# A change to a kernel

A Trainium2 kernel in raw Bass. Each change is traced through the code before it is run; then its result is given, and at the end why.

## The inputs

From the reference program:

~~~python
kernel_name = 'mk_gnn_resnorm_d4_gnn_r16_a76f2f'
~~~

The reference program's inputs, by name, type and shape:

~~~text
x: float32 [6250, 256]
src: int32 [100000]
dst: int32 [100000]
edge_attr_128: float32 [100000, 128]
edge_weight: float32 [100000]
L0_gnn_W: float32 [256, 256]
L0_gnn_b: float32 [256]
L1_gnn_W1: float32 [256, 256]
L1_gnn_b1: float32 [256]
L1_gnn_W2: float32 [256, 256]
L1_gnn_b2: float32 [256]
L1_gnn_eps: float32 []
L1_gnn_gamma: float32 [256]
L1_gnn_beta: float32 [256]
L2_gnn_eps: float32 [1]
L2_gnn_W1: float32 [256, 256]
L2_gnn_b1: float32 [256]
L2_gnn_g1: float32 [256]
L2_gnn_be1: float32 [256]
L2_gnn_W2: float32 [256, 256]
L2_gnn_b2: float32 [256]
L2_gnn_g2: float32 [256]
L2_gnn_be2: float32 [256]
L3_gnn_w_W: float32 [256, 256]
L3_gnn_w_b: float32 [256]
L3_gnn_ew_W: float32 [128, 256]
L3_gnn_ew_b: float32 [256]
L3_gnn_a_W: float32 [768, 1]
L3_gnn_a_b: float32 [1]
~~~

## The kernel

This version passes the check below. Parts that the changes do not touch are left out, as marked.

~~~python
from contextlib import ExitStack
import concourse.bass as bass
from concourse import mybir
P = 128
ALU = mybir.AluOpType
ACT = mybir.ActivationFunctionType
F32 = mybir.dt.float32
I32 = mybir.dt.int32
BF16 = mybir.dt.bfloat16
U8 = mybir.dt.uint8
AX_X = mybir.AxisListType.X
N_NODES = 6250
N_EDGES = 100000
D = 256
D_EDGE = 128
KC = D // P
# ... lines 17 to 53 left out
EC = 4
ES = SC * SG // EC
AR = 4
# ... lines 57 to 75 left out
def wait(eng, sem, n):
    if not isinstance(n, int) or n > 0:
        eng.wait_ge(sem, n)
# ... lines 79 to 122 left out
    for i in range(RG3):
        body(i, 0, i)
    with eng.Fori(1, ITERS // RG3) as b:
        for u in range(RG3):
            body(b * RG3 + u, b, u)
    body(ITERS - 1, ITERS // RG3, 0)
def ring_group_3(b, u, k):
    return b, u * RG + k
def edge_piece(eng, n, edge_round):
    first, end = PIECES[n]
    edge_round(first)
    with eng.Fori(first + 1, end - 1) as i:
        edge_round(i)
    edge_round(end - 1, last=True)
def each_batch(body, first=0, end=NB):
    for b in range(first, end):
        body(b, b % 2, min(SB, T - b * SB))
def gnn_program(nc, a, out):
    with ExitStack() as ctx:
        def sb(name, shape, dt=F32):
            return ctx.enter_context(nc.sbuf_tensor(name, shape, dt))
        table = [nc.dram_tensor(f"table{i}", [NPAD, HW if i == 3 else D], F32).ap() for i in range(4)]
        rec_src = nc.dram_tensor("rec_src", [LIST + SPARE, 4], F32).ap()
        rec_dst = nc.dram_tensor("rec_dst", [LIST + SPARE, 2], F32).ap()
        X = sb("X", [P, T, D])
        ACC = sb("ACC", [P, T * D])
        ZT = sb("ZT", [P, T * HW])
        meta_src = sb("meta_src", [P, SLOTS, 4])
        meta_dst = sb("meta_dst", [P, SLOTS3, 2])
        tile_src = sb("tile_src", [P, SUMS + 1], I32)
        tile_dst = sb("tile_dst", [P, SUMS + 1], I32)
        reset = sb("reset", [P, SLOTS3])
        cslot = sb("cslot", [P, SLOTS3])
        sel_x = sb("sel_x", [P, P])
        unit_at = sb("unit_at", [P, 2 * (UC + 1) + UC], I32)
        unit_tile = sb("unit_tile", [P, UC])
        donor = sb("donor", [P, 2, 52], U8)
        W = sb("W", [P, 2 * KC, D])
        bc = sb("bc", [P, 3, D])
        ewW = sb("ewW", [P, D])
        xT = sb("xT", [P, 2, KC, SB * P])
        z1 = sb("z1", [P, SB * D])
        ident = sb("ident", [P, P])
        iota = sb("iota", [P, P])
        ones = sb("ones", [P, P])
        before = sb("before", [P, P])
        bias16 = sb("bias16", [P, 2, D], BF16)
        ones16 = sb("ones16", [P, P], BF16)
        col = sb("col", [P, 24])
        ends = sb("ends", [P, 3, 3, T])
        small = sb("small", [P, 6, T])
# ... lines 174 to 180 stand in the diff
        unordered = sb("unordered", [P, 2])
        seen = sb("seen", [P, 1], I32)
        token = sb("token", [P, 1])
        lane_no = sb("lane_no", [P, 1])
        att = sb("att", [P, 5, G])
        runmax = sb("runmax", [P, 2, 1 + G])
        corr = sb("corr", [P, 2, G])
        rsum = sb("rsum", [P, 2, G])
        ev = sb("ev", [P, G])
        bias = sb("bias", [P, 2, G])
        mv = sb("mv", [P, KC, 8])
        acc3 = ACC[:, :].rearrange("p (t w) -> p t w", w=D)
        accd = acc3[:, :, 0:D]
        ztf = ZT[:, 0:KC * NPAD].rearrange("p (k n) -> p k n", k=KC)
        ht = ZT[:, :].rearrange("p (t w) -> p t w", w=HW)
        o = T * HW - R * HW
        ring = ZT[:, o:].rearrange("p (s w) -> p s w", w=HW)
        o = T * HW - R3 * HW
        ring_3 = ZT[:, o:].rearrange("p (s w) -> p s w", w=HW)
        o = 0
        logit = ZT[:, o:o + G * P].rearrange("p (s e) -> p s e", e=P)
        o += G * P
        probT = ZT[:, o:o + G * P].rearrange("p (s e) -> p s e", e=P)
        assert o + G * P <= T * HW - R3 * HW
        sel = xT[:, :, :, :].rearrange("p q k n -> p q (k n)")[:, :, 0:G * P].rearrange("p b (s e) -> p b s e", e=P)
        other_out = z1[:, :].rearrange("p (q j d) -> p q j d", q=1, j=SB)
        other = z1[:, 0:G * P].rearrange("p (s e) -> p s e", e=P)
        rows_ = ZT[:, 0:15 * COLS].rearrange("p (r c) -> p r c", c=COLS)
        key = [rows_[:, 0].bitcast(I32), rows_[:, 1].bitcast(I32)]
        bucket, pos = rows_[:, 2], rows_[:, 3]
        run = [rows_[:, 4], rows_[:, 5]]
        ibuf = rows_[:, 6].bitcast(I32)
        rec_of = [rows_[:, 7].bitcast(I32), rows_[:, 8].bitcast(I32)]
        pay_src = ZT[:, 9 * COLS:13 * COLS].rearrange("p (c f) -> p c f", f=4)
        pay_dst = ZT[:, 13 * COLS:15 * COLS].rearrange("p (c f) -> p c f", f=2)
        pay = [pay_src, pay_dst]
        mask = ACC[:, 0:T * COLS // 4].bitcast(U8).rearrange("p (b c) -> p b c", b=T)
        o = T * COLS // 4
        attr = ACC[:, o:o + AR * EC * D_EDGE].rearrange("p (b c d) -> p b c d", b=AR, d=D_EDGE)
        assert o + AR * EC * D_EDGE <= T * D
        sidx = z1[:, 0:SG * SC].bitcast(I32).rearrange("p (k c) -> p k c", k=SG)
        spay = z1[:, SG * SC:3 * SG * SC].rearrange("p (k c f) -> p k c f", k=SG, f=2)
        slot_no = reset
        later, giving, of_bin, of_place = [cslot[0:T, i * 64:i * 64 + T] for i in range(4)]
        row_key, row_units = ends[:, 0, 0, :], ends[:, 0, 1, :]
        row_starts, row_whole, row_flag = [ends[:, 1, j, :] for j in range(3)]
        row_filled, row_need, row_line = [ends[:, 2, j, :] for j in range(3)]
        row_from = small[:, 3, :]
        one_hot = cslot[0:T, 0:SLOTS]
        one_hot_3 = cslot[0:T, :]
        cols = att[:, :, :].rearrange("p i g -> p (i g)")
        bins = corr[:, :, :].rearrange("p i g -> p (i g)")
        end_at = ends[:, 0, 2, :].bitcast(I32)
        Xf = X[:, :, :].rearrange("p t d -> p (t d)")
        job_xT = [None, z1[:, 0:2 * D], bc[:, 0:2, :].rearrange("p v d -> p (v d)")]
        job_z = z1[:, 2 * D:4 * D]
        stats = [cslot[:, 0:KC * n * 6].rearrange("p (k b s) -> p k b s", k=KC, b=n) for n in (NJ, NB)]
        b2_left, b2_term = ZT[:, 0:D], ZT[:, D:D + P].bitcast(BF16)
        unit_rows = [ZT[:, 0:(UC + 1) * P * f].rearrange("p (c e f) -> p c e f", e=P, f=f) for f in (4, 2)]
        assert (UC + 1) * P * 4 <= T * HW - R * HW
        flat_src = meta_src[:, :, :].rearrange("p s f -> p (s f)")
        wsum = flat_src[:, 0:SLOTS3 + 1]
        past_3 = flat_src[0:T, 1024:1024 + SLOTS3]
# ... lines 244 to 254 stand in the diff
        meta = [meta_src, meta_dst, meta_src, meta_dst]
        value_3 = tile_dst[:, 0:SLOTS3].bitcast(F32)
        bin_tile = [tile[:, 0:SUMS].rearrange("p (b i) -> p b i", i=BIN + 1) for tile in (tile_src, tile_dst)]
        table_at = [flat_dst[:, 400:400 + SUMS], z1[:, 128:128 + SUMS]]
        def job_norms(n):
            o = 24 if n == 2 else 0
            return ends[:, 1, :, :].rearrange("p i t -> p (i t)")[:, o:o + 24].rearrange("p (j s) -> p j s", j=2)
        def norms(n):
            o = 160 + (2 * SB * 12 if n == 2 else 0)
            return cslot[:, o:o + 2 * SB * 12].rearrange("p (q j s) -> p q j s", q=2, j=SB)
        EWB, A3, B1, L2B1, G1, BE1, L2B2, G2, BE2 = range(0, 18, 2)
        EPS1, EPS2, AB = 18, 19, 20
        ps = ctx.enter_context(nc.psum_tensor("ps", [P, 8, 512], F32))
        psf = ps[:, :, :].rearrange("p b c -> p (b c)")
        lane_x = [ends[:, 0, n, :] for n in range(2)]
        node_no = ps[:, 7, 0:P]
        cross_sum = ps[:, 6, 0:D]
# ... lines 272 to 277 stand in the diff
            return (7 if c == UC else c), 0
        def list_3(c, i):
            n = min(P, SLOTS3 - c * P)
            return ps[:, (0, 1, 2, 3, 6, 7, 0)[c], i * P:i * P + n]
        def slot_done(n, j):
            return n + (2 if j % 2 == 0 and j + 1 < G else 1)
        def att_bank(q):
            return psf[:, (4 + 2 * q) * 512:(4 + 2 * q) * 512 + G * P]
        names = """units_known pads_set list_ready list_in list_psum listed cross_ready lanes_ready chain_psum
          bin_psum bins_ready offset_psum order_known branch_chain past_psum x_head split_chain scat2_ready token2 edge_part split_ready w_ready weighed one_ready
          keys_compared start_psum placed place_psum place_known offsets_3 tables_ready bias_split job_in job_w job_step0 job_step3 acc_zeroed
          scaled mask_part run_done prefix_out ew_psum lin_ready consts
          ident_ready zeroed keys_in x_in fill_in table_in stored weights_in
          cols_in dve_chain counted prefix scanned ranked carried record_ready ends_ready
          endT_psum past_ready tile_ready wT_psum wT_ready xT_psum
          xT_sbuf z_psum z_sbuf y_psum y_used attrT_psum attrT_sbuf ez_psum pay_ready
          idx_token sel_ready summed added eps_ready
          ln_step2 ln_step3 job_step1a job_step1b job_step1c job_step0b job_step3b stats_may act_may rows_done scale_ready acc_scaled bn_in
          bn_var bn_sqrt bn_scale bn_applied back_psum back_used s1_ready h_step h_relu c_psum
          c_ready ht_ready ev_ready ne_ready mask_logit t_psum max_ready bias_ready
          corr_ready probT_ready p_psum"""
        sem = {n: ctx.enter_context(nc.semaphore(n)) for n in names.split()}
        gathered = [ctx.enter_context(nc.semaphore(f"gathered{i}")) for i in range(RG3)]
        scattered = [ctx.enter_context(nc.semaphore(f"scattered{i}")) for i in range(SG)]
        ln_var = [ctx.enter_context(nc.semaphore(f"ln_var{i}")) for i in range(5)]
        ln_ready = [ctx.enter_context(nc.semaphore(f"ln_ready{i}")) for i in range(5)]
        ln_sqrt = [ctx.enter_context(nc.semaphore(f"ln_sqrt{i}")) for i in range(5)]
        fetched = [ctx.enter_context(nc.semaphore(f"fetched{i}")) for i in range(UC + 1)]
        scattered2 = [ctx.enter_context(nc.semaphore(f"scattered2_{i}")) for i in range(SG)]
        attr_in = [ctx.enter_context(nc.semaphore(f"attr_in{i}")) for i in range(AR)]
        TABLE_IN = [16 * (NB + T * i) for i in range(4)]
        ROWS = [0, NJ, 2 * NJ, 2 * NJ + NB]
        WEIGHTS = [80, 160, 192, 256]
        XB = {0: 0, 1: NB, 2: NB + NJ, 3: NB + 2 * NJ}
        XS = {0: 0, 1: 2 * NB, 2: 2 * NB + NJ, 3: 2 * NB + 2 * NJ}
        ZB = {1: 0, 2: NJ, "2b": 2 * NJ}
        YB = {0: 0, 1: NB, 3: NB + NJ}
        JB = {1: 0, 2: NJ}
        ESTEPS = COLS // EC
        KEYS_IN = 7 * 16
        FILL_IN = 4 * 16
        def ring_filled(layer, r, k):
            n = (2 + k) % RG
            return gathered[n], r * (16 * G) + 16 * G * (layer * RING_USES[n] + 1 + (2 + k) // RG)
        def ring_slots_3(e):
            return slice(e % RG3 * G, (e % RG3 + 1) * G)
        def ring_filled_3(b, e):
            n = e % RG3
            return gathered[n], b * (RG * 16 * G) + 16 * G * (3 * RING_USES[n] + e // RG3 + 1)
        def tiles(view, b, nt):
            return view[:, b * SB:b * SB + nt] if isinstance(b, int) else view[:, bass.ds(b * SB, nt)]
        def nodes(b, n):
# ... lines 330 to 355 left out
        def _(sp):
# ... lines 357 to 364 left out
            sp.dma_start(bc[:, 0, :], a["L0_gnn_b"].rearrange("(a d) -> a d", a=1).to_broadcast([P, D])).then_inc(sem["weights_in"], 16)
            sp.dma_start(ewW[:, :], a["L3_gnn_ew_W"]).then_inc(sem["weights_in"], 16)
            aw = a["L3_gnn_a_W"].rearrange("n o -> (n o)")
            sp.dma_start(bc[:, 1, :], aw[2 * D:3 * D].rearrange("(a d) -> a d", a=1).to_broadcast([P, D])).then_inc(sem["weights_in"], 16)
            sp.dma_start(bc[:, 2, :], a["L3_gnn_ew_b"].rearrange("(a d) -> a d", a=1).to_broadcast([P, D])).then_inc(sem["weights_in"], 16)
# ... lines 370 to 373 left out
            with nc.allow_non_contiguous_dma(reason="a few hundred words, once"):
# ... lines 375 to 378 left out
                for c, v in ((EPS1, a["L1_gnn_eps"]), (EPS2, a["L2_gnn_eps"]), (AB, a["L3_gnn_a_b"])):
                    sp.dma_start(col[:, c:c + 1], v.rearrange("(a d) -> a d", a=1).to_broadcast([P, 1])).then_inc(sem["cols_in"], 16)
# ... lines 381 to 391 left out
            def load_attr(i, u0=0, u1=ES):
                for u in range(u0, u1):
                    n = i * ES + u
                    wait(sp, sem["pay_ready"], n - (AR - 1))
                    c = bass.ds(n * EC, EC)
                    sp.dma_start(attr[0:120, u % AR, :, :], rows[0:120, c, :]).then_inc(attr_in[u % AR], 16)
                    sp.dma_start(attr[120:EP, u % AR, :, :], rows[120:EP, c, :]).then_inc(attr_in[u % AR], 16)
            for n, (first, past) in enumerate(PIECES):
                load_attr(first, 0, AR)
                if n > 0:
                    each_batch(store0, ROWS_AT[n - 1], ROWS_AT[n])
                load_attr(first, AR, ES)
# ... lines 404 to 407 left out
            def load_weights(w1, w2, vectors):
# ... lines 409 to 411 left out
                for j, v in enumerate(vectors):
                    sp.dma_start(bc[:, j, :], v.rearrange("(a d) -> a d", a=1).to_broadcast([P, D])).then_inc(sem["weights_in"], 16)
# ... lines 414 to 420 left out
            sp.wait_ge(sem["pay_ready"], ESTEPS)
# ... lines 422 to 448 left out
        def _(pool):
# ... lines 450 to 490 left out
            def scatter_src(c0, c1):
                for c in range(c0, c1):
                    if c % (SC * SG) == 0 and c // (SC * SG) in BLOCKS:
                        pool.wait_ge(sem["record_ready"], BLOCKS.index(c // (SC * SG)) + 1)
                    if c % EC == 0:
                        pool.wait_ge(sem["pay_ready"], c // EC + 1)
# ... lines 497 to 507 left out
            def fetch_list_3():
# ... lines 509 to 513 left out
                for c in range(UC):
# ... lines 515 to 517 left out
                    pool.tensor_tensor(keys, keys, unit_tile[0:n, c:c + 1].to_broadcast([n, P]), ALU.subtract).then_inc(sem["lanes_ready"], 1)
# ... lines 519 to 537 left out
                for s in range(SLOTS3 if layer == 3 else SLOTS):
                    if layer < 2 and s % CH == 0:
                        pool.wait_ge(sem["listed"], layer * UC + s // CH + 1)
                    if layer == 3 and s == 0:
                        pool.wait_ge(sem["listed"], 3 * UC)
                    if s >= depth:
                        used = s - depth
                        pool.wait_ge(sem["summed"], layer * SUMS + (used + 1 if layer == 3 else used + used // BIN + 2))
                    pool.indirect_dma_start(
                        rows[:, s % depth, 0:width], None, table[layer],
                        bass.IndirectOffsetOnAxis(ap=ids[:, s, 0:1].bitcast(I32), axis=0)).then_inc(gathered[s // G % groups], 16)
            pool.wait_ge(sem["fill_in"], FILL_IN)
            scatter_src(0, COLS)
            pool.wait_ge(sem["list_in"], 16)
            with pool.If(read_order(pool) > 0):
                pool.wait_ge(sem["idx_token"], 1)
                pool.tensor_tensor(token[0:1, :], token[0:1, :], token[0:1, :], ALU.add).then_inc(sem["token2"], 1)
                scatter_dst()
                pool.wait_ge(sem["token2"], SITERS * SG + 1)
                for k in range(SG):
                    pool.wait_ge(scattered2[k], 16 * SC * SITERS)
            for k in range(SG):
                pool.wait_ge(scattered[k], 16 * COLS // SG)
            fetch_list(0, rec_src)
            gather(0)
            fetch_list(1, rec_dst)
            gather(1)
            gather(2)
            fetch_list_3()
            split_last_bias()
            gather(3)
        @block.scalar
        def _(act):
            def copy_xT(phase, used, used0):
                def body(b, q, nt):
                    wait(act, sem["xT_psum"], b + (XB[phase] + 1))
                    wait(act, sem[used], b + (used0 - 1))
                    for k in range(KC):
                        nc.scalar.copy(xT[:, q, k, 0:nt * P], ps[:, 2 * q + k, 0:nt * P]).then_inc(sem["xT_sbuf"], 1)
                return body
            act.wait_ge(sem["wT_psum"], 1)
            act.wait_ge(sem["weights_in"], WEIGHTS[0])
            nc.scalar.copy(W[:, KC:2 * KC, :], ps[:, 6, :].rearrange("p (k d) -> p k d", k=KC)).then_inc(sem["wT_ready"], 1)
            def rows0(b, q, nt):
                copy_xT(0, "y_psum", YB[0])(b, q, nt)
                wait(act, sem["y_psum"], b + 1)
                wait(act, sem["table_in"], b * 16)
                nc.scalar.copy(z1[:, 0:nt * D], psf[:, 512 * 4:512 * 4 + nt * D]).then_inc(sem["y_used"], 1)
            act.wait_ge(sem["cols_in"], 16 * 12)
            act.wait_ge(sem["fill_in"], FILL_IN)
            act.wait_ge(sem["ew_psum"], 1)
            nc.scalar.copy(ewT, ps[:, 6, 0:D]).then_inc(sem["lin_ready"], 1)
# ... lines 590 to 596 stand in the diff
                wait(act, sem["ez_psum"], n - 3)
                nc.scalar.copy(attrT[:, u % 4, :], ps[:, u % 2, :]).then_inc(sem["attrT_sbuf"], 1)
            def hand_scatter(i):
                for k in range(SG):
                    wait(act, scattered2[k], i * (16 * SC))
                    c = bass.ds(i * (SG * SC) + k * SC, SC)
                    nc.scalar.copy(sidx[:, k, :], rec_of[1][:, c]).then_inc(sem["scat2_ready"], 1)
                    nc.scalar.copy(spay[:, k, :, 0:2], pay[1][:, c, :]).then_inc(sem["scat2_ready"], 1)
            def edge_round(i, last=False):
                for u in range(ES):
                    if not (last and u == ES - 1):
                        copy_attrT(i * ES + u + 1, u + 1)
            for n, (first, end) in enumerate(PIECES):
                if n > 0:
                    each_batch(rows0, ROWS_AT[n - 1], ROWS_AT[n])
                copy_attrT(first * ES, 0)
                edge_piece(act, n, edge_round)
            with act.If(read_order(act) > 0):
                act.wait_ge(sem["record_ready"], len(BLOCKS))
                act.wait_ge(sem["table_in"], TABLE_IN[0])
                rounds(act, SITERS, hand_scatter)
            def root_job(n):
                def body(j):
                    act.wait_ge(ln_var[n], j + 1)
                    s = job_norms(n)[:, 0:in_job(j), :]
                    nc.scalar.activation(s[:, :, 9], s[:, :, 8], ACT.Sqrt).then_inc(ln_sqrt[n], 1)
                return body
            def normalize_job(n, layer, which):
                def body(j):
                    rows = x_rows(own_tiles(mybir.EngineType.Activation, which, places(j)))
                    act.wait_ge(ln_ready[n], j + 1)
                    act.sem_inc(sem["act_may"], 1)
                    for i, row in enumerate(rows):
                        ins = nc.scalar.activation(row, place(acc3, j, i), ACT.Identity, scale=job_norms(n)[:, i, 10:11],
                                                   bias=job_norms(n)[:, i, 11:12])
                    ins.then_inc(sem["rows_done"], 1)
                    act.wait_ge(sem["rows_done"], j + (ROWS[layer] + 1))
                    act.sem_inc(sem["act_may"], 1)
                    nc.scalar.activation(pair(ACC, j), ones[:, 0:1].to_broadcast([P, in_job(j) * D]), ACT.Copy,
                                         scale=0.0).then_inc(sem["acc_zeroed"], 1)
                return body
            def copy_pair(layer, j):
                n = in_job(j) * P
                act.wait_ge(sem["xT_psum"], j + (XB[layer] + 1))
                wait(act, sem["z_psum"], j + ZB[layer])
                into = job_xT[layer].rearrange("p (k n) -> p k n", k=KC)[:, :, 0:n]
                nc.scalar.copy(into, ps[:, 4, :].rearrange("p (k n) -> p k n", k=KC)[:, :, 0:n]).then_inc(sem["xT_sbuf"], 1)
            def hidden_pair(j):
                n = in_job(j) * P
                act.wait_ge(sem["z_psum"], j + (ZB[1] + 1))
                act.wait_ge(sem["y_psum"], j + YB[1])
                for m in range(KC):
# ... lines 649 to 771 left out
            def exponentials(g, q):
# ... lines 773 to 777 left out
                for j in range(G):
                    nc.scalar.activation(probT[:, j, :], att_bank(q)[:, j * P:(j + 1) * P], ACT.Exp,
                                         bias=bias[:, q, j:j + 1], accum_out=rsum[:, q, j:j + 1]).then_inc(sem["probT_ready"], 1)
            def copy_probs(g, q):
                wait(act, sem["p_psum"], g + 1)
                wait(act, sem["summed"], g * G + (3 * SUMS - G))
                nc.scalar.copy(sel[:, q, :, :].rearrange("p s e -> p (s e)"), att_bank(q)).then_inc(sem["sel_ready"], 1)
# ... lines 785 to 831 left out
        def _(pe):
# ... lines 833 to 839 left out
            def order_tiles(n):
# ... lines 841 to 853 left out
                nc.tensor.matmul(ps[:, 7, 400:400 + T], cols[0:T, 31:32].to_broadcast([T, P]), of_place, start=True, stop=True)
                nc.tensor.matmul(ps[:, 7, 340:340 + T], cols[0:T, 3:4].to_broadcast([T, P]), of_place, start=True,
# ... lines 856 to 864 left out
                for bank, at, val in ((6, 400, bins[0:T, 1:2]), (6, 450, cols[0:T, 17:18]), (7, 400, bins[0:T, 7:8])):
                    nc.tensor.matmul(ps[:, bank, at:at + T], val.to_broadcast([T, P]), ident[0:T, 0:T], start=True, stop=True)
# ... lines 867 to 869 left out
            def order_slots_3():
                pe.wait_ge(sem["offsets_3"], 1)
                for c in range(UC):
                    n = min(P, SLOTS3 - c * P)
                    mm = nc.tensor.matmul(ps[0:n, 7, 480 + 2 * c:482 + 2 * c], one_hot_3[:, c * P:c * P + n], endT[0:T, 0, 2:4],
                                          start=True, stop=True)
                mm.then_inc(sem["offset_psum"], 1)
            def turn_list(n):
                for c in (UC, *range(UC)):
                    pe.wait_ge(fetched[c], 16 * (n + 1))
                    m = T if c == UC else CH
                    bank, at = list_home(n, c)
                    for f in range((4, 2)[n]):
                        mm = nc.tensor.transpose(ps[:, bank, at + f * m:at + (f + 1) * m], unit_rows[n][0:m, c, :, f], ident[0:m, 0:m])
                    mm.then_inc(sem["list_psum"], 1)
            def turn(phase, view):
                def body(b, q, nt):
                    wait(pe, sem["xT_sbuf"], b * 2 + (XS[phase] - 2))
                    src = tiles(view, b, nt)
                    for k in range(KC):
                        for j in range(nt):
                            mm = nc.tensor.transpose(ps[:, 2 * q + k, j * P:(j + 1) * P],
                                                     src[:, j, k * P:(k + 1) * P], ident[:, :])
                    mm.then_inc(sem["xT_psum"], 1)
                return body
            def rows_out(b, nt, lhs, w0, b0, used0, bias_row=None):
                wait(pe, sem["y_used"], b + used0)
                for j in range(nt):
                    o = ps[:, b0 + j // 2, (j % 2) * D:(j % 2 + 1) * D]
                    if bias_row is not None:
                        nc.tensor.matmul(o, ones16[:, :], bias_row, start=True, stop=False)
                    for k in range(KC):
                        mm = nc.tensor.matmul(o, lhs(k, j), W[:, w0 + k, :], start=(k == 0 and bias_row is None),
                                              stop=(k == KC - 1))
                mm.then_inc(sem["y_psum"], 1)
            def columns_out(b, q, nt, rhs, w0, batch0):
                wait(pe, sem["z_sbuf"], 2 * batch0 + max(b - 1, 0) * 2)
                for m in range(KC):
                    for k in range(KC):
                        mm = nc.tensor.matmul(ps[:, 4 + 2 * q + m, 0:nt * P], W[:, w0 + k, m * P:(m + 1) * P], rhs(k),
                                              start=(k == 0), stop=(k == KC - 1))
                mm.then_inc(sem["z_psum"], 1)
            pe.wait_ge(sem["weights_in"], WEIGHTS[0])
            pe.wait_ge(sem["ident_ready"], 2)
            for k in range(KC):
                for m in range(KC):
                    mm = nc.tensor.transpose(ps[:, 6, k * D + m * P:k * D + (m + 1) * P],
                                             W[:, m, k * P:(k + 1) * P], ident[:, :])
            mm.then_inc(sem["wT_psum"], 1)
            pe.wait_ge(sem["wT_ready"], 1)
            pe.wait_ge(sem["zeroed"], 5)
            pe.wait_ge(sem["split_ready"], 2)
            def first_rows(b, q, nt):
                if b * SB == HEAD_TILES:
                    pe.wait_ge(sem["x_in"], 32)
                turn(0, X)(b, q, nt)
                wait(pe, sem["xT_sbuf"], b * 2 + 2)
                rows_out(b, nt, lambda k, j: xT[:, q, k, j * P:(j + 1) * P], KC, 4, YB[0], bias16[:, 0, :])
            pe.wait_ge(sem["cols_in"], 16 * 12)
            for m in range(KC):
                mm = nc.tensor.transpose(ps[:, 6, m * P:(m + 1) * P], ewW[:, m * P:(m + 1) * P], ident[:, :])
# ... lines 931 to 937 stand in the diff
                                      lin[:, m:m + 1], start=(m == 0), stop=(m == KC - 1))
            mm.then_inc(sem["ew_psum"], 1)
            counts(0)
            def turn_attr(i, u):
                q, n = u % 2, i * ES + u
                wait(pe, attr_in[u % AR], i * (32 * ES // AR) + 32 * (u // AR + 1))
                wait(pe, sem["attrT_sbuf"], n - 1)
                for j in range(EC):
                    mm = nc.tensor.transpose(ps[:, q, j * P:(j + 1) * P], attr[:, u % AR, j, :], ident[:, :])
                mm.then_inc(sem["attrT_psum"], 1)
            def edge_z(i, u):
                q, n = u % 2, i * ES + u
                wait(pe, sem["attrT_sbuf"], n + 1)
                wait(pe, sem["pay_ready"], n - 1)
# ... lines 952 to 958 stand in the diff
                    if not (last and u == ES - 1):
                        turn_attr(i, u + 1)
                    edge_z(i, u)
            for n, (first, end) in enumerate(PIECES):
                if n > 0:
                    pe.wait_ge(sem["pay_ready"], first * ES)
                    pe.wait_ge(sem["x_head"], 16)
                    each_batch(first_rows, ROWS_AT[n - 1], ROWS_AT[n])
                    pe.wait_ge(sem["y_used"], ROWS_AT[n])
                turn_attr(first, 0)
                edge_piece(pe, n, edge_round)
            order_tiles(0)
            order_slots_3()
            counts(1)
            order_tiles(1)
            pe.wait_ge(sem["tables_ready"], 2)
            pe.wait_ge(sem["pay_ready"], ESTEPS)
            pe.wait_ge(sem["attrT_sbuf"], ESTEPS)
            turn_list(0)
            def slot_sums(layer, r, k):
                g, n = group_of(r, k), sums_until(layer, r, k)
                first = 1 if k % 2 == 0 else 0
                wait(pe, *ring_filled(layer, r, k))
                wait(pe, sem["sel_ready"], g + (layer * GROUPS + 1))
                if first:
                    wait(pe, sem["cross_ready"], bin_of(r, k) + (layer * T + 1))
                    wait(pe, sem["added"], n - BIN)
                    nc.tensor.matmul(cross_sum, sel_x[:, :], ring[:, (2 + k) % RG * G, 0:D], start=True,
                                     stop=True).then_inc(sem["summed"], 1)
                for j in range(G):
                    if j % 2 == 0:
                        wait(pe, sem["added"], n + j - (G - 2))
                    nc.tensor.matmul(slot_sum(j), sel[:, k % 2, j, :], ring[:, (2 + k) % RG * G + j, 0:D],
                                     start=True, stop=True).then_inc(sem["summed"], 1)
            def slot_sums_3(g, q, b, e):
                wait(pe, *ring_filled_3(b, e))
                wait(pe, sem["sel_ready"], g + (3 * GROUPS + 1))
                for j in range(G):
                    n = g * G + (3 * SUMS + j)
                    if j % 2 == 0:
                        wait(pe, sem["added"], n - G + min(2, G - j))
                    nc.tensor.matmul(slot_sum(j), sel[:, q, j, :], ring_3[:, ring_slots_3(e), 0:D][:, j, :],
                                     start=True, stop=True).then_inc(sem["summed"], 1)
            def keep_warm(bank):
                nc.tensor.matmul(ps[:, bank, :].rearrange("p (j e) -> p j e", e=P), ident[:, :],
                                 ident[:, :].rearrange("p (o e) -> p o e", o=1).to_broadcast([P, 4, P]), start=True, stop=True)
            def sums_round(r):
                for k in quarters(r):
                    slot_sums(0, r, k)
            for r in range(-1, 1):
                sums_round(r)
# ... lines 1010 to 1013 left out
            def turn_pair(layer, j):
                wait(pe, sem["job_in"], JB[layer] + j + 1)
                pe.wait_ge(sem["xT_sbuf"], XS[layer] + j)
                for k in range(KC):
                    for i in range(in_job(j)):
                        mm = nc.tensor.transpose(ps[:, 4, k * D + i * P:k * D + (i + 1) * P],
                                                 acc3[:, 2 * j + i, k * P:(k + 1) * P], ident[:, :])
                mm.then_inc(sem["xT_psum"], 1)
            def columns_pair(layer, j):
# ... lines 1023 to 1027 left out
                for m in range(KC):
                    for k in range(KC):
                        mm = nc.tensor.matmul(ps[:, 5, m * D:m * D + n], W[:, k, m * P:(m + 1) * P],
                                              job_xT[layer][:, k * D:k * D + n], start=(k == 0), stop=(k == KC - 1))
                mm.then_inc(sem["z_psum"], 1)
            def rows_pair(j):
# ... lines 1034 to 1036 left out
                for i in range(in_job(j)):
                    o = y_pair(j, i)
                    nc.tensor.matmul(o, ones16[:, :], bias16[:, 0, :], start=True, stop=False)
                    for k in range(KC):
                        mm = nc.tensor.matmul(o, job_z[:, k * D + i * P:k * D + (i + 1) * P], W[:, KC + k, :], start=False,
                                              stop=(k == KC - 1))
                mm.then_inc(sem["y_psum"], 1)
# ... lines 1044 to 1075 left out
            def turn_list_3(c):
                n = min(P, SLOTS3 - c * P)
                pe.wait_ge(sem["lanes_ready"], c + 1)
                for i, f in enumerate((0, 1, 3)):
                    mm = nc.tensor.transpose(list_3(c, i), rows_3[c][0:n, :, f], ident[0:n, 0:n])
                mm.then_inc(sem["list_psum"], 1)
# ... lines 1082 to 1100 left out
            def turn_back(b, q, nt):
                pe.wait_ge(sem["bn_applied"], (NB + b + 1) * KC)
                wait(pe, sem["back_used"], b - 1)
                for j in range(nt):
                    for k in range(KC):
                        c = (j % 2) * D + k * P
                        src = ztf[:, k, nodes(b, nt * P)][:, j * P:(j + 1) * P]
                        mm = nc.tensor.transpose(ps[:, 2 * q + j // 2, c:c + P], src, ident[:, :])
                mm.then_inc(sem["back_psum"], 1)
# ... lines 1110 to 1127 left out
            def turn_logits(g, q):
                wait(pe, sem["mask_logit"], g + 1)
                wait(pe, sem["sel_ready"], g + (3 * GROUPS - 1))
                for j in range(G):
                    mm = nc.tensor.transpose(att_bank(q)[:, j * P:(j + 1) * P], logit[:, j, :], ident[:, :])
                mm.then_inc(sem["t_psum"], 1)
            def turn_probs(g, q):
                wait(pe, sem["probT_ready"], (g + 1) * G)
                for j in range(G):
                    mm = nc.tensor.transpose(att_bank(q)[:, j * P:(j + 1) * P], probT[:, j, :], ident[:, :])
                mm.then_inc(sem["p_psum"], 1)
# ... lines 1139 to 1160 left out
        def _(dve):
# ... lines 1162 to 1173 left out
            v.memset(attr[96:P, :, :, :], 0.0).then_inc(sem["zeroed"], 1)
# ... lines 1175 to 1183 left out
            def tile_counts(n, which):
# ... lines 1185 to 1192 left out
                with dve.Fori(0, T) as b:
                    v.tensor_scalar(mask[:, bass.ds(b, 1), :].rearrange("p o c -> p (o c)"), bucket,
                                    iota[:, bass.ds(b, 1)], None, ALU.is_equal, ALU.add,
                                    accum_out=small[:, which, bass.ds(b, 1)]).then_inc(sem["counted"], 1)
# ... lines 1197 to 1201 left out
                v.tensor_copy(small[:, 2, :], ps[:, 7, 64:64 + T]).then_inc(sem["prefix_out"], 1)
                dve.wait_ge(sem["prefix_out"], n + 1)
# ... lines 1204 to 1381 left out
                    v.tensor_scalar(into[:, slots, 0].bitcast(I32), found[:, 0, :], float(N_NODES - 1), None, ALU.min)
                    if n == 0:
                        v.tensor_copy(into[:, slots, 2], found[:, 2, :])
                        v.tensor_copy(into[:, slots, 3], found[:, 3, :])
                    v.tensor_tensor(into[:, slots, 1], found[:, 1, :], table_at[n][:, slots], ALU.subtract).then_inc(sem["listed"], 1)
                dve.wait_ge(sem["listed"], (n + 1) * UC)
                link(v.tensor_scalar(lane_x[n], into[:, 0:SLOTS:BIN, 1], -float(P), None, ALU.add))
            def take_list_3():
                for c in range(UC):
                    n = min(P, SLOTS3 - c * P)
                    slots = slice(c * P, c * P + n)
                    dve.wait_ge(sem["list_psum"], 2 * (UC + 1) + c + 1)
                    v.tensor_scalar(meta_dst[:, slots, 0].bitcast(I32), list_3(c, 0), float(N_NODES - 1), None, ALU.min)
                    v.tensor_copy(meta_dst[:, slots, 1], list_3(c, 1))
                    v.tensor_copy(value_3[:, slots], list_3(c, 2)).then_inc(sem["listed"], 1)
                dve.wait_ge(sem["listed"], 3 * UC)
                v.tensor_scalar(past_3, slot_no[0:T, :], endT[0:T, 0, 1:2], None, ALU.is_ge).then_inc(sem["past_ready"], 1)
            def slot_tiles_3():
                dve.wait_ge(sem["past_psum"], 1)
                h = SLOTS3 // 2
                for j in range(2):
                    ins = v.tensor_scalar(tile_src[:, j * h:(j + 1) * h], ps[:, 2 + j, 0:h], float(T - 1), float(D), ALU.min, ALU.mult)
                ins.then_inc(sem["tile_ready"], 1)
            def rank_block(which, block, c0, c1):
                base = (which * (len(BLOCKS) - 1) + block) * T
                for b in range(T):
                    wait(dve, sem["ranked"], base + b - 1)
                    if c0 > 0:
                        wait(dve, sem["carried"], (block - 1) * T + b + 1)
                    v.tensor_tensor_scan(run[b % 2][:, c0:c1], ones[:, 0:1].to_broadcast([P, c1 - c0]), mask[:, b, c0:c1],
                                         small[:, 5, b:b + 1], ALU.mult, ALU.add).then_inc(sem["scanned"], 1)
                    dve.wait_ge(sem["scanned"], base + b + 1)
                    if c1 < COLS:
                        v.tensor_copy(small[:, 5, b:b + 1], run[b % 2][:, c1 - 1:c1]).then_inc(sem["carried"], 1)
                    wait(dve, sem["ranked"], base + b)
                    v.copy_predicated(pos[:, c0:c1], mask[:, b, c0:c1], run[b % 2][:, c0:c1]).then_inc(sem["ranked"], 1)
                dve.wait_ge(sem["ranked"], base + T)
                v.tensor_copy(rec_of[which][:, c0:c1], pos[:, c0:c1]).then_inc(sem["record_ready"], 1)
                dve.wait_ge(sem["record_ready"], which * (len(BLOCKS) - 1) + block + 1)
            def rank_src(block):
                rank_block(0, block, BLOCKS[block] * SC * SG, BLOCKS[block + 1] * SC * SG)
            tile_counts(0, 0)
            bases()
            spare_rows()
            rank_src(0)
            link(v.tensor_copy(pay_dst[:, :, 0], key[0]))
            v.tensor_copy(pay_dst[:, :, 1], key[1]).then_inc(sem["list_ready"], 1)
            dve.wait_ge(sem["cols_in"], 16 * 12)
            v.tensor_scalar(col[:, EPS1:EPS2 + 1], col[:, EPS1:EPS2 + 1], 1.0, None, ALU.add).then_inc(sem["eps_ready"], 1)
            dve.wait_ge(sem["weights_in"], WEIGHTS[0])
            dve.wait_ge(sem["fill_in"], FILL_IN)
            link(v.memset(zsum[:, :, :, :], 0.0))
# ... lines 1434 to 1451 stand in the diff
            edge_round(0)
            for block in range(1, len(RANK_AT)):
                with dve.Fori(max(RANK_AT[block - 1], 1), RANK_AT[block]) as i:
                    edge_round(i)
                rank_src(block)
            with dve.Fori(RANK_AT[-1], SITERS) as i:
                edge_round(i)
            dve.wait_ge(sem["pay_ready"], ESTEPS)
            bin_lanes()
            order_tiles(0)
            order_slots_3()
            tile_counts(1, 1)
            bases()
            with dve.If(read_order(dve) > 0):
                linked[0] = "branch_chain"
                spare_rows()
                rank_block(1, 0, 0, COLS)
                linked[0] = "dve_chain"
            dve.wait_ge(sem["table_in"], TABLE_IN[0])
            order_tiles(1)
            dve.wait_ge(sem["x_in"], 32)
            link(v.memset(ACC[:, :], 0.0))
            take_list(0)
            def select(layer, r, k):
                g, m = group_of(r, k), meta[layer]
                if layer == 2:
                    wait(dve, sem["scaled"], g)
                else:
                    wait(dve, sem["summed"], sums_until(layer, r, k - 1))
                into, done = (other, "one_ready") if layer == 2 else (sel[:, k % 2, :, :], "sel_ready")
                v.tensor_tensor(into, node_no.rearrange("p (o e) -> p o e", o=1).to_broadcast([P, G, P]),
                                m[:, bass.ds(g * G, G), 1:2].to_broadcast([P, G, P]), ALU.is_equal).then_inc(sem[done], 1)
                if k % 2 == 0:
                    b = bin_of(r, k)
                    lane = lane_x[layer % 2][:, bass.ds(b, 1)]
                    if layer == 2:
                        weight = m[:, bass.ds(g * G, 1), 2:3].rearrange("p o f -> p (o f)")
                        wait(dve, sem["summed"], sums_until(2, r, k - 1))
                        v.tensor_scalar(sel_x[:, :], iota[:, :], lane, weight, ALU.is_equal, ALU.mult).then_inc(sem["cross_ready"], 1)
                    else:
                        v.tensor_scalar(sel_x[:, :], iota[:, :], lane, None, ALU.is_equal).then_inc(sem["cross_ready"], 1)
            def registers(tiles, at, n):
                _, found = nc.values_load_multi_w_load_instructions(
                    tiles[0:1, bass.ds(at, n)], engines=(mybir.EngineType.DVE,), min_val=0,
                    max_val=(T - 1) * D, skip_runtime_bounds_check_because="a slot's tile is one of T")
                return found
            def tile_sums(tiles, i, k):
                return registers(tiles, i * R + k * G, G)
            def accumulate(layer, r, k):
                first = 1 if k % 2 == 0 else 0
                into = registers((tile_src, tile_dst, tile_src)[layer], sums_until(0, r, k), G + first)
# ... lines 1503 to 1691 left out
            def node_rows(b, q, nt):
# ... lines 1693 to 1698 left out
                for j in range(nt):
# ... lines 1700 to 1702 left out
                    v.scalar_tensor_tensor(tile_of(X, b, j), row, 1.0, bc[:, 1, :], ALU.mult, ALU.mult,
                                           accum_out=s1[:, one])
                    ins = v.scalar_tensor_tensor(other_out[:, 0, j, :], row, 1.0, bc[:, 2, :], ALU.mult, ALU.mult,
                                                 accum_out=s2[:, one])
# ... lines 1707 to 1855 left out
~~~

## The check

Each version is built for the chip and then run in the instruction-level simulator with its race detector on. The run must end, and the outputs must be finite and agree with the reference within bounds. A version can fail by a data race, a semaphore race, a deadlock, NaN or inf, wrong values, a read of memory that it has not written, or a refusal by the build. The simulator fills memory that was never written with NaN and refuses most reads of bytes that still belong to an earlier tile.

## Change 1, to the kernel above

~~~diff
--- before.py
+++ after.py
@@ -174,7 +174,7 @@
         s1 = sb("s1", [P, T])
         s2 = sb("s2", [P, T])
         lin = sb("lin", [P, KC + 1])
-        zsum = sb("zsum", [P, 2, 2, EC])
+        zsum = sb("zsum", [P, 2, 1, EC])
         endT = sb("endT", [P, 3, 4])
         tile_at = sb("tile_at", [P, 2, T], I32)
         next_key = sb("next_key", [P, 1], I32)
@@ -244,11 +244,10 @@
         rows_3 = [flat_src[:, c * 4 * P:(c + 1) * 4 * P].rearrange("p (e f) -> p e f", f=4) for c in range(UC - 1)]
         rows_3.append(z1[:, 0:4 * P].rearrange("p (e f) -> p e f", f=4))
         relu_out = flat_src[:, 0:2 * EC * D].rearrange("p (q j d) -> p q j d", q=2, j=EC)
-        line_out = flat_src[:, 2 * EC * D:2 * EC * (D + P)].rearrange("p (q j d) -> p q j d", q=2, j=EC)
         a_relu = bc[:, 1, :]
         flat_dst = meta_dst[:, :, :].rearrange("p s f -> p (s f)")
         ewT = flat_dst[:, 0:D]
-        w_line = flat_dst[:, D:D + P]
+        w_line = flat_dst[:, D:D + 1]
         term = z1[:, 0:D].bitcast(BF16).rearrange("p (i d) -> p i d", i=2)
         left = z1[:, D:3 * D].rearrange("p (i d) -> p i d", i=2)
         attrT = xT[:, :, :, :].rearrange("p q k n -> p (q k) n")
@@ -272,6 +271,8 @@
         def y_pair(j, i):
             bank = 6 if isinstance(j, int) and j >= NJ - 2 else 5
             return ps[:, bank, i * D:(i + 1) * D]
+        def line_sum(q):
+            return ps[:, 6, 400 + q * EC:400 + (q + 1) * EC]
         def slot_sum(j):
             return ps[:, j // 2, (j % 2) * D:(j % 2 + 1) * D]
         def list_home(n, c):
@@ -590,7 +591,7 @@
             nc.scalar.activation(lin[:, 0:KC], col[:, A3:A3 + KC], ACT.Copy, scale=SLOPE).then_inc(sem["lin_ready"], 1)
             nc.scalar.activation(a_relu, a_relu, ACT.Copy, scale=1.0 - SLOPE).then_inc(sem["w_ready"], 1)
             act.wait_ge(sem["ew_psum"], 2)
-            nc.scalar.copy(w_line, ps[:, 6, D:D + P]).then_inc(sem["w_ready"], 1)
+            nc.scalar.copy(w_line, ps[:, 6, D:D + 1]).then_inc(sem["w_ready"], 1)
             nc.scalar.copy(lin[:, KC:KC + 1], ps[:, 6, D + P:D + P + 1]).then_inc(sem["w_ready"], 1)
             def copy_attrT(n, u):
                 wait(act, sem["attrT_psum"], n + 1)
@@ -931,7 +932,7 @@
             mm.then_inc(sem["ew_psum"], 1)
             pe.wait_ge(sem["lin_ready"], 2)
             for m in range(KC):
-                nc.tensor.matmul(ps[:, 6, D:D + P], lin[:, m:m + 1].to_broadcast([P, P]), ewT[:, m * P:(m + 1) * P],
+                nc.tensor.matmul(ps[:, 6, D:D + 1], ewT[:, m * P:(m + 1) * P], lin[:, m:m + 1],
                                  start=(m == 0), stop=(m == KC - 1))
             for m in range(KC):
                 mm = nc.tensor.matmul(ps[:, 6, D + P:D + P + 1], col[:, EWB + m:EWB + m + 1].to_broadcast([P, P]),
@@ -952,7 +953,8 @@
                 for j in range(EC):
                     o = ps[:, 2 + 2 * q + j // 2, (j % 2) * D:(j % 2 + 1) * D]
                     nc.tensor.matmul(o, ones16[:, :], bias16[:, 1, :], start=True, stop=False)
-                    mm = nc.tensor.matmul(o, attrT[:, u % 4, j * P:(j + 1) * P], ewW[:, :], start=False, stop=True)
+                    nc.tensor.matmul(o, attrT[:, u % 4, j * P:(j + 1) * P], ewW[:, :], start=False, stop=True)
+                    mm = nc.tensor.matmul(line_sum(q)[:, j:j + 1], attrT[:, u % 4, j * P:(j + 1) * P], w_line, start=True, stop=True)
                 mm.then_inc(sem["ez_psum"], 1)
             def edge_round(i, last=False):
                 for u in range(ES):
@@ -1434,18 +1436,15 @@
             dve.wait_ge(sem["w_ready"], 3)
             def edge_sums(i, u):
                 q, n = u % 2, i * ES + u
-                wait(dve, sem["edge_part"], n * 8)
+                wait(dve, sem["edge_part"], n * EC)
                 wait(dve, sem["ez_psum"], n + 1)
                 for j in range(EC):
                     z = ps[:, 2 + 2 * q + j // 2, (j % 2) * D:(j % 2 + 1) * D]
                     v.scalar_tensor_tensor(relu_out[:, q, j, :], z, 0.0, a_relu, ALU.max, ALU.mult,
                                            accum_out=zsum[:, q, 0, j:j + 1]).then_inc(sem["edge_part"], 1)
-                for j in range(EC):
-                    v.scalar_tensor_tensor(line_out[:, q, j, :], attr[:, u % AR, j, :], 1.0, w_line, ALU.mult, ALU.mult,
-                                           accum_out=zsum[:, q, 1, j:j + 1]).then_inc(sem["edge_part"], 1)
-                wait(dve, sem["edge_part"], n * 8 + 8)
+                wait(dve, sem["edge_part"], n * EC + EC)
                 v.scalar_tensor_tensor(pay_src[:, bass.ds(n * EC, EC), 3], zsum[:, q, 0, :], lin[:, KC:KC + 1],
-                                       zsum[:, q, 1, :], ALU.add, ALU.add).then_inc(sem["pay_ready"], 1)
+                                       line_sum(q), ALU.add, ALU.add).then_inc(sem["pay_ready"], 1)
             def edge_round(i):
                 for u in range(ES):
                     edge_sums(i, u)
~~~

### Trace

1. The hunks in order.
- H1: `zsum` shrinks from `[P, 2, 2, EC]` to `[P, 2, 1, EC]`.
- H2: `line_out` is removed; `w_line` becomes one column, `flat_dst[:, 256:257]`.
- H3: new `line_sum(q)` is PSUM bank 6, columns 400..403 for q=0 and 404..407 for q=1, all 128 partitions.
- H4: ScalarE copies `ps[:, 6, 256:257]` into `w_line`; the `w_ready` increments are unchanged.
- H5: the `w_line` matmul swaps operands and writes one column of bank 6.
- H6: `edge_z` gains one matmul per j into `line_sum(q)[:, j:j + 1]`; `ez_psum` moves to it.
- H7: `edge_sums` loses the `line_out` loop; `edge_part` counts become `n * EC` and `n * EC + EC`; the last VectorE instruction reads `line_sum(q)`.

2. H1, H7: `zsum` and counts. The remaining uses are `zsum[:, q, 0, ...]` and the whole-tensor memset, so index 1 is gone. Each step now adds 4 to `edge_part`. Step 0 waits for 0 (skipped) and then 4; step 1 waits 4, then 8; the last step n waits 4n, then 4n+4. Each count equals the increments issued before it. The last instruction has one PSUM tensor input, `line_sum(q)`, with shape [128, 4] like `zsum[:, q, 0, :]`; that is legal.

3. H5, H4: the value. The matmul computes lhsT.T @ rhs, with lhsT `ewT[:, m*P:(m+1)*P]` [128, 128] and rhs `lin[:, m:m + 1]` [128, 1]. The output is [128, 1], with partition e holding the sum over d of ewT[d, e]·lin[d], accumulated over m = 0, 1. Formerly the same vector lay along the free axis. The following group at column 384 starts after this one has stopped, so its `start=True` clears bits only. ScalarE reads after `ew_psum` ≥ 2. In H6, attrT[:, j] is [feature, edge], so attrT.T @ `w_line` gives one value per edge partition, the same sum the removed loop formed. The arithmetic agrees.

4. H6: accumulation flags. The new matmul is a single `start=True, stop=True` in bank 6, while `o` lies in banks 2 to 5, so no open group is cleared. Columns j = 0..3 are all written before `ez_psum` rises, and the Trainium skill ("PSUM — Partial Sum Buffer") states that matmuls complete in program order.

5. H6: is `w_line` written before TensorE reads it? `edge_z` has only `wait(pe, sem["attrT_sbuf"], n + 1)` and `wait(pe, sem["pay_ready"], n - 1)`. TensorE shows no wait on `w_ready`. ScalarE's copy into `w_line` precedes `copy_attrT(first * ES, 0)` on the ScalarE queue, and that later copy raises `attrT_sbuf` to 1. The same page calls the ScalarE queue strict FIFO, so the copies into `w_line` and out of column 384 come before the copy whose completion TensorE awaits. The order rests on that queue alone; whether the detector credits it, the Trainium skill does not say. At worst this is another race.

6. H7: removed waits and reads. The removed loop held no wait, but it read `attr`, whose reload is gated by `wait(sp, sem["pay_ready"], n - (AR - 1))`. TensorE's `turn_attr(n)` still precedes `ez_psum` n+1 and so `pay_ready` n+1; the reload remains safe.

7. H3, H6, H7: same-byte order on `line_sum`. Step n writes `line_sum(n % 2)`, last read by VectorE at step n−2, whose increment makes `pay_ready` equal n−1. The wait `pay_ready >= n - 1` covers that, and the read follows `wait(dve, sem["ez_psum"], n + 1)`. Bytes are ordered.

8. Same bank: are step n's read and step n+1's write kept apart? Before the change q=0 used banks 2, 3 and q=1 banks 4, 5, so the overlap was bank-disjoint. Now both halves share bank 6.
- Step 0: TensorE writes columns 400..403 and raises `ez_psum` to 1. VectorE then runs four relu sums and reads columns 400..403.
- Step 1: TensorE waits `attrT_sbuf` ≥ 2; the `pay_ready` wait is for 0 and does nothing. `copy_attrT(1)` waits `attrT_psum` ≥ 2 and `ez_psum` ≥ −2, neither involving VectorE. TensorE writes columns 404..407 with no edge to or from VectorE's step-0 read.
- Middle step, for example n=7: TensorE waits `pay_ready` ≥ 6, meaning VectorE finished step 5. VectorE's step-6 read of columns 400..403 waits only `ez_psum` ≥ 7 and `edge_part` ≥ 28. TensorE's step-7 write to columns 404..407 is free against it.
- Last step: the same pair, n−1 against n.

The PSUM page states that two engines on one bank and quadrant collide even at disjoint columns, and that guards go by bank, not address. Both accesses span all four quadrants. The `start=True` write also clears the written-bits over the whole bank, including the columns being read; the data stays. This is an unordered TensorE write against a VectorE read of bank 6 on every step. The double buffering makes overlap in time likely too: TensorE's step n+1 and VectorE's step n are released at nearly the same moment, and VectorE's narrow read falls after four 256-wide instructions, while TensorE touches bank 6 four times in its step.

9. Other users of bank 6. `order_tiles(0)` on TensorE follows the last `edge_z` and contains a matmul into `ps[:, 6, 400:400 + T]`, the very bytes of `line_sum`; TensorE's `pay_ready >= ESTEPS` wait stands later. VectorE waits `pay_ready >= ESTEPS` before `bin_lanes()` and its own `order_tiles(0)`. The waits inside TensorE's `order_tiles` are left out, so this stays undecided. `first_rows` uses `rows_out` with b0 = 4, banks 4 + j//2, and it is fenced by `pay_ready >= first * ES` before and `y_used >= ROWS_AT[n]` after, whichever banks it reaches. The banks of `counts(0)` are left out.

10. Weighing. The build has no printed reason to refuse: one-column outputs already fit a bank, and operands are fp32 at aligned addresses. Counts close, so no deadlock is expected, and values agree by step 3. The fault that stands on printed lines is step 8, a missing order between TensorE's write of `line_sum(1)` and VectorE's read of `line_sum(0)` in bank 6, present from steps 0 and 1 onward whatever the schedule. Step 5 is a weaker candidate of the same kind. The forecast is a data race by PSUM bank conflict; a pass would require the detector to overlook disjoint columns of one bank.

Verdict before the run: it fails with a data race (chance of passing: 27 in 100).

### Result

The version failed with a data race.

~~~text
PsumBankConflict: PSUM bank conflict (core 0): DVE READ(ps) and the earlier PE WRITE(ps) both use PSUM bank 6, partitions 0-31, and nothing orders them: the earlier instruction is PE instruction #48 and engine DVE is only synchronized with PE instructions through #32.
Prior Instruction I-20166 :  PE Matmult out=[dt.float32@ps_set+3479:[[4096, 128], [1, 1]]] in=[dt.float32@meta_dst_set+256:[[1664, 128], [1, 1]], dt.float32@xT_set+896:[[2048, 128], [1, 128]]] start_tensor_calc=True stop_tensor_calc=True tile_size=(128, 128) tile_position=(0, 0)  update:S[ez_psum]++1
Current Instruction I-29140 : DVE TensorScalarPtr wait:S[edge_part]>=4 out=[dt.float32@ZT_set+7203:[[12593, 128], [4, 4]]] in=[dt.float32@zsum_set:[[8, 128], [1, 4]], dt.float32@lin_set+2:[[3, 128], [1, 1]], dt.float32@ps_set+3472:[[4096, 128], [1, 4]]] op0=AluOpType.add reverse0=False op1=AluOpType.add reverse1=False apply_transpose=False is_tensor_scalar_addr=False is_scalar_tensor_tensor=True is_tensor_tensor_scan=False negate_second_output=False  update:S[pay_ready]++1
~~~

## Trying a fix

Step 8 found it: PE #48 writes offset 3479, bank 6 column 407, `line_sum(1)` of step 1, unordered against DVE's step-0 read of columns 400..403, offset 3472. The `line_sum` matmuls need `pay_ready` at n; the banks 2 to 5 matmuls may keep n - 1.

~~~diff
--- before.py
+++ after.py
@@ -955,4 +955,6 @@
                     nc.tensor.matmul(o, ones16[:, :], bias16[:, 1, :], start=True, stop=False)
                     nc.tensor.matmul(o, attrT[:, u % 4, j * P:(j + 1) * P], ewW[:, :], start=False, stop=True)
+                wait(pe, sem["pay_ready"], n)
+                for j in range(EC):
                     mm = nc.tensor.matmul(line_sum(q)[:, j:j + 1], attrT[:, u % 4, j * P:(j + 1) * P], w_line, start=True, stop=True)
                 mm.then_inc(sem["ez_psum"], 1)
~~~

Step n touches bank 6 only after VectorE's step n-1 read, and VectorE's step n read follows `ez_psum` n+1. No cycle arises: the n-th `pay_ready` needs only `ez_psum` n, from the step before. Both writes at steps 0 and 1 were already simulated without a report. The remaining risk is bank 6 in `order_tiles(0)`, whose left-out waits are likely on VectorE results produced after the last `pay_ready`. A pass is expected. Chance of passing: 87 in 100.

The patched version passed the check.

The run confirms that order on `pay_ready` n clears the report; it was not run on a chip. The patch cures the fault. It gives up an overlap: the `line_sum` matmuls of step n, and the `turn_attr` queued behind them, now wait for VectorE's whole step n-1; the matmuls into banks 2 to 5 of step n+1 waited for it already. The two halves of `line_sum` no longer buffer anything. The forecast's `order_tiles(0)` waits were a guess at left-out lines; the run raised no report there. Its sentence that both writes at steps 0 and 1 were simulated without a report is false for step 1: the report names a write of step 1, PE #48, as the earlier instruction.

## Why change 1 failed

The Trainium skill, "PSUM — Partial Sum Buffer", gives the rule: two engines on one bank and quadrant collide even at disjoint columns. A chip is harmed whenever the two accesses overlap in time, with a collision error and reads that can return wrong data (not run).

Before the change the matmul outputs `o` lay in banks 2, 3 or 4, 5 by q, and the line sums never passed through PSUM, so a wait lagging two steps was enough.

The trace in hindsight. Step 8 decided it: its pair of steps 0 and 1 is the reported pair. Its "on every step" is too wide: the first step of each later piece follows `pe.wait_ge(sem["pay_ready"], first * ES)`, which orders that write after all earlier reads.

Step 8's "released at nearly the same moment" was a timing guess, not run; the message reports only missing order.

Step 5's doubt, no printed TensorE wait on `w_ready`, also stands in the patched version. The checker accepts it there, which settles nothing about the chip.

Step 9 rested on left-out lines for the waits and extent of `order_tiles` and for `counts(0)`. The patched version keeps both halves in bank 6, columns 400 to 407, and raises no report.

To carry over. When a change adds a small double-buffered PSUM output, check whether its halves lie in different banks, or in different 32-partition quadrants of one bank, since otherwise a wait that lags two steps orders the same bytes but lets one half's write meet the other half's read. Halves that share a bank and a quadrant need each write ordered against the other half's read, as by a wait on the step just before.
